# A change to a kernel

A Trainium2 kernel in raw Bass. Each change is traced through the code before it is run; then its result is given, and at the end why.

## The inputs

From the reference program:

~~~python
kernel_name = 'mk_seq_preln_d1_jaxref_r8_ab4b14'
~~~

The reference program's inputs, by name, type and shape:

~~~text
L0_attn_x: float32 [4, 1024, 128]
L0_attn_Wq: float32 [128, 128]
L0_attn_Wk: float32 [128, 128]
L0_attn_Wv: float32 [128, 128]
L0_attn_Wo: float32 [128, 128]
L0_attn_W_down_kv: float32 [128, 32]
L0_attn_W_up_k: float32 [32, 128]
L0_attn_W_up_v: float32 [32, 128]
L0_ffn_kernel: bfloat16 [128, 128]
L0_ffn_input_scale: float32 [1]
L0_ffn_kernel_scale: float32 [1]
L0_ffn_bias: bfloat16 [128]
~~~

## The kernel

This version passes the check below. Parts that the changes do not touch are left out, as marked.

~~~python
import concourse.bass as bass
from concourse import mybir
from contextlib import ExitStack
F32 = mybir.dt.float32
BF16 = mybir.dt.bfloat16
I32 = mybir.dt.int32
ALU = mybir.AluOpType
ACT = mybir.ActivationFunctionType
AX = mybir.AxisListType
B, S, D = 4, 1024, 128
H, HD = 16, 8
DL = 32
P = 128
NT = B * S // P
NB = S // P
HG = 4
G = H // HG
CH = 512
VW = HD + 1
SCALE = 1.0 / (float(D) ** 0.5 + 1e-8)
CLAMP = 10000.0
EPS = 1e-5
SCORE_BOUND = 40.0
VALUE_BOUND = 1e16
NORM_LIMIT = (SCORE_BOUND / SCALE) ** 2 / 1.02
PLUS, MINUS = range(2)
NEG, POS = range(2)
NAN_SCALE = 3.0e38 / (464.0 * 464.0)
OVER_464 = 7.333670881280613e+35
TABLE = 2 * S - P
PARTS = 3
PRODUCTS = 8
STAGED = 4
STORED = 3
KL = S // 2
KP = S - 2 * P
KN = 2 * KP
def key_cols(v, kc):
    at = KP + (kc - 2) * P if v == 1 else KL + kc * P if kc < 2 else (kc - 2) * P
    return slice(at, at + P)
PIECES = ("early keys", "early queries", "late keys", "late queries")
FIRST_PIECES = ("early queries -", "early keys -", "early queries +", "early keys", "late keys", "late queries")
def pieces_made(b, piece):
    if b == 0:
        return FIRST_PIECES.index(piece) + 1
    return len(FIRST_PIECES) + len(PIECES) * (b - 1) + PIECES.index(piece) + 1
def pieces_out(b, which):
    return 2 * b + (1 if b > 0 else 0)
RSQRT_MAGIC = float(0x5F3759DF)
UNITS = 2 * B
QUADS = UNITS * G * NB
SLOTS = 2 * QUADS
UNIT_QUADS = G * NB
STREAM = 2 * UNIT_QUADS
RING = 4
F32_GROUPS = 1
FIRST_ORDER = (0, 1, 2, 3, 4, 5, 6, 7)
SECOND_ORDER = (4, 5, 6, 7, 2, 3, 0, 1)
ORDERS = [tuple(4 * ((_qh + _i) % 2) + _i // 2 for _i in range(NB)) for _qh in range(2)]
WORK, PV = 7, 6
def place_of(quad):
    unit, rest = divmod(quad, UNIT_QUADS)
    g, i = divmod(rest, NB)
    return unit, g, (ORDERS[unit % 2] if quad >= 2 * NB else SECOND_ORDER if quad >= NB else FIRST_ORDER)[i]
def variant(quad):
    unit, _, kc = place_of(quad)
    r = kc - 4 * (unit % 2)
    if r < 0 or r > 3:
        return (PLUS if r < 0 else MINUS), None
    if r < 2:
        return PLUS, (0, (r + 1) * P, (1 - r) * P)
    return MINUS, (r * P, CH, 2 * P)
FIXED = [0]
for _s in range(SLOTS):
    FIXED.append(FIXED[-1] + (variant(_s // 2)[1] is not None))
FIRST_VALUES = 1
JOBS = [(FIRST_VALUES, "v", 0), (3, "v", 1), (10, "q", 1), (22, "n", 0)]
def is_shared(unit):
    return unit // 2 < B - 1
TAIL_ROWS = [34 if is_shared(_u) else 28 for _u in range(UNITS)]
TAIL_PRODUCTS = [36 if is_shared(_u) else 30 for _u in range(UNITS)]
for _u in range(1, UNITS):
    JOBS += [(_u * UNIT_QUADS + _q, _k, _u - 1) for _q, _k in (
        (14, "proj"), (TAIL_ROWS[_u], "xqT"), (TAIL_PRODUCTS[_u], "y"))]
for _b in range(B - 1):
    JOBS += [(_b * STREAM + _q, _k, 2 * (_b + 1) + _h) for _q, _k, _h in (
        (6 if _b else 14, "T", 0), (18, "T", 1), (22 if _b else 26, "k", 0), (26 if _b else 30, "k", 1),
        (30 if _b else 34, "q", 0), (38, "q", 1), (50, "v", 0), (54, "v", 1))]
    JOBS += [(_b * STREAM + 60, "n", _b + 1)]
JOBS += [(3 * STREAM + 18, "flags", 0), (3 * STREAM + 20, "flag", 0)]
JOBS += [((UNITS - 1) * UNIT_QUADS + _q, "turn", _g) for _g, _q in enumerate((12, 18, 26))]
JOBS.sort()
assert len({_q for _q, _, _ in JOBS}) == len(JOBS)
LOOPED_UNITS = 2 * B
JOB_ORDER = [(_k, _i) for _, _k, _i in JOBS] + [(_k, UNITS + _n) for _n in range(LOOPED_UNITS) for _k in ("proj", "xqT", "y")]
PE_SIDE = {_q: (_k, _i) for _q, _k, _i in JOBS}
DVE_SIDE = {_q + (_q > FIRST_VALUES): (_k, _i) for _q, _k, _i in JOBS}
def build(nc, x, wq, wkT, wvT, wo, wd, wuk, wuv, w8, s_in, s_k, bias, decay_rows, decay_table,
          const_cols, out, qt_dram, kt_dram, qp_dram, kp_dram):
    with ExitStack() as ctx:
        def sb(name, shape, dt=F32):
            return ctx.enter_context(nc.sbuf_tensor(name, shape, dt))
        def sem(name):
            return ctx.enter_context(nc.semaphore(name))
        X = sb("X", [P, 2, NB, D])
        xnT = sb("xnT", [P, S])
        qT = sb("qT", [P, S])
        kT = sb("kT", [P, S])
        Qs = sb("Qs", [P, G, 2, 2, 2, CH], BF16)
        Ks = sb("Ks", [P, G, 2, KN], BF16)
        parts = sb("parts", [P, 2, PARTS, S], BF16)
        sq = sb("sq", [P, 2, S])
# ... lines 113 to 116 left out
        V = sb("V", [P, NT, H, VW])
        probs = sb("probs", [P, RING, HG, CH])
        decay = sb("decay", [P, 2, S])
        pv_out = sb("pv_out", [P, 2, CH])
        o_raw = sb("o_raw", [P, 2, CH])
        den = sb("den", [P, 2, CH])
        rec = sb("rec", [P, 4 * HG])
        wide = den[:, UNITS % 2, :]
        OT = sb("OT", [P, 2, CH])
        X1 = sb("X1", [P, 2, CH])
# ... lines 127 to 173 left out
        ps = ctx.enter_context(nc.psum_tensor("ps", [P, 8, CH], F32))
        ps_all = ps[:, :, :].rearrange("p b n -> p (b n)")
        work, pv = ps[:, WORK, :], ps[:, PV, :]
# ... lines 177 to 196 left out
        xn_ready = [sem(f"xn_ready{h}") for h in range(2)]
        tr_ps = sem("tr_ps")
        xnT_ready = sem("xnT_ready")
# ... lines 200 to 226 left out
        moved = [sem(f"moved{i}") for i in range(2)]
        ot_ready = sem("ot_ready")
# ... lines 229 to 253 left out
        def halves(name, whole):
            return (sem(name), 1), (whole, UNITS)
# ... lines 256 to 262 left out
        LAST = UNITS - 1
        HALF = CH // 2
# ... lines 265 to 282 left out
        g_otr = sem("g_otr")
        def emptied(kind, i):
            if kind in ("T", "q", "k", "v"):
                return {"T": xnT_ready, "q": q_sb, "k": k_sb, "v": v_sb}[kind], i + 1
            if kind in ("proj", "xqT", "y"):
                return {"proj": x1_ready, "xqT": xqT_ready, "y": y_ready}[kind], i + 1
            return {"turn": turned, "n": tops_ready, "flags": oks_ready, "flag": flag_ready}[kind], i + 1
        first_rows, second_rows = slice(0, 4), slice(4, NB)
        block = ctx.enter_context(nc.Block())
        def rows(unit):
            return slice(unit * CH, (unit + 1) * CH)
        @block.sync
        def _(sp):
            x_t = x.rearrange("(t p) d -> p t d", p=P)
            def load_x(b):
                sp.dma_start(X[:, b % 2, :, :], x_t[:, b * NB:(b + 1) * NB, :]).then_inc(x_in[b], 16)
# ... lines 299 to 302 left out
            def spread_decay(half, count):
                cols = slice(half * CH, (half + 1) * CH)
                sp.dma_start(decay[:, :, cols], decay_rows.rearrange("o (a n) -> o a n", a=2)[:, :, cols]
                             .broadcast_to([P, 2, CH])).then_inc(count, 16)
# ... lines 307 to 317 left out
            def store_keys(b, piece, to, at):
                n = to.stop - to.start
                sp.wait_ge(parts_ready, pieces_made(b, piece))
                for j in range(STORED):
                    rows = slice(PARTS * j, min(PARTS * j + PARTS, PRODUCTS))
                    sp.dma_start(kp_dram[b, :, rows, to], parts[:, 0, j:j + 1, at:at + n]
                                 .broadcast_to([P, rows.stop - rows.start, n])).then_inc(parts_out[0], 16)
            def store_queries(b, piece, qh, signs=slice(0, 2)):
                sp.wait_ge(parts_ready, pieces_made(b, piece))
                cols = slice(signs.start * CH, signs.stop * CH)
                for j in range(STORED):
                    rows = slice(PARTS * j, min(PARTS * j + PARTS, PRODUCTS))
                    sp.dma_start(qp_dram[b, :, rows, qh * S + cols.start:qh * S + cols.stop],
                                 parts[:, 1, 0:rows.stop - rows.start, cols]).then_inc(parts_out[1], 16)
            def load_keys(b, g, cols, count):
                for i in range(2):
                    heads = slice(32 * i + HD * g, 32 * i + HD * g + HD)
                    k_rows = kp_dram[b].rearrange("(t p) r n -> p r t n", t=2)[heads, :, :, :]
                    sp.dma_start(Ks[64 * i:64 * i + 64, g, :, cols],
                                 k_rows.rearrange("d r t n -> (d r) t n")[:, :, cols]).then_inc(count, 16)
            def load_queries(b, g, halves, count):
                cols = slice(halves.start * S, halves.stop * S)
                for i in range(2):
                    heads = slice(32 * i + HD * g, 32 * i + HD * g + HD)
                    q_rows = qp_dram[b].rearrange("(t p) r n -> p r t n", t=2)[heads, :, :, :]
                    sp.dma_start(Qs[64 * i:64 * i + 64, g, :, halves, :, :].rearrange("p t h v n -> p t (h v n)"),
                                 q_rows.rearrange("d r t n -> (d r) t n")[:, :, cols]).then_inc(count, 16)
            def load_first_queries(g, v, count):
                for i in range(2):
                    heads = slice(32 * i + HD * g, 32 * i + HD * g + HD)
                    q_rows = qp_dram[0].rearrange("(t p) r n -> p r t n", t=2)[heads, :, :, :]
                    sp.dma_start(Qs[64 * i:64 * i + 64, g, :, 0, v, :],
                                 q_rows.rearrange("d r t n -> (d r) t n")[:, :, v * CH:(v + 1) * CH]).then_inc(count, 16)
            def stage(b, g):
                for which in range(2):
                    sp.wait_ge(parts_out[which], 16 * STORED * pieces_out(b + 1, which))
                load_keys(b, g, slice(0, KN), stage_in[g])
                load_queries(b, g, slice(0, 2), stage_in[g])
            def stage_first(b, g):
                for which in range(2):
                    sp.wait_ge(parts_out[which], 16 * STORED * (pieces_out(b, which) + 1))
                load_keys(b, g, early, stage_in[g])
                load_queries(b, g, slice(0, 1), stage_in[g])
            def stage_second(b, g):
                for which in range(2):
                    sp.wait_ge(parts_out[which], 16 * STORED * pieces_out(b + 1, which))
                load_keys(b, g, slice(0, KL), stage_late[g])
                load_queries(b, g, slice(1, 2), stage_late[g])
            def store_qk(b):
                cols = slice(b * S, (b + 1) * S)
                sp.wait_ge(k_sb, 2 * b + 2)
                sp.dma_start(kt_dram[:, cols], kT[:, :]).then_inc(kt_out, 16)
                sp.wait_ge(q_sb, 2 * b + 2)
                sp.dma_start(qt_dram[:, cols], qT[:, :]).then_inc(qt_out, 16)
            def load_x1(unit):
                if unit >= 2:
                    sp.wait_ge(stored[unit % 2], 16 * (unit // 2))
                order = "(p t) d -> p t d" if unit == LAST else "(t p) d -> p t d"
                sp.dma_start(X1[:, unit % 2, :].rearrange("p (t d) -> p t d", d=D),
                             x[rows(unit % UNITS), :].rearrange(order, p=P)).then_inc(x1_in[unit % 2], 16)
            def store_result(unit):
                sp.wait_ge(res_ready, unit + 1)
                sp.dma_start(out[rows(unit % UNITS), :].rearrange("(t p) d -> p t d", p=P),
                             X1[:, unit % 2, :].rearrange("p (t d) -> p t d", d=D)).then_inc(stored[unit % 2], 16)
            def gather(group):
                unit, g = divmod(group, G)
                sp.wait_ge(pv_copied, group + 1)
                for j in range(HG):
                    h = HG * j + g
                    sp.dma_start(den[HD * h:HD * h + HD, unit % 2, :],
                                 pv_out[32 * j + HD:32 * j + HD + 1, group % 2, :].rearrange("p (o n) -> p o n", o=1)
                                 .broadcast_to([1, HD, CH])).then_inc(moved[group % 2], 16)
                    sp.dma_start(o_raw[HD * h:HD * h + HD, unit % 2, :],
                                 pv_out[32 * j:32 * j + HD, group % 2, :]).then_inc(moved[group % 2], 16)
            early = slice(KL, KN)
            early_keys = (slice(KL, 2 * KL), slice(2 * KL, KN))
# ... lines 394 to 405 left out
            def late_pieces(g):
                if g == 0:
                    store_keys(0, "late keys", slice(0, KL), 0)
                    store_qk(0)
                    store_queries(0, "late queries", 1)
                elif g == 1:
                    for first in range(F32_GROUPS):
                        stage(0, first)
                    for later in range(F32_GROUPS, G):
                        load_keys(0, later, slice(0, KL), stage_late[later])
                        load_queries(0, later, slice(1, 2), stage_late[later])
            for unit in range(UNITS):
                b, qh = divmod(unit, 2)
                for g in range(G):
# ... lines 420 to 437 left out
                    if qh == 0 and g == (2 if b == 0 else 0) and b < B - 2:
                        sp.wait_ge(tr_ps, 2 * b + 2)
                        load_x(b + 2)
                    if qh == 1 and g == 0 and b < B - 1:
# ... lines 442 to 446 left out
            def store_last():
                for i in range(2):
                    sp.wait_ge(*res_halves[i])
                    sp.dma_start(out[rows(LAST), :].rearrange("(p t) d -> p (t d)", p=P)[:, piece_cols[i]],
                                 X1[:, LAST % 2, piece_cols[i]]
                                 ).then_inc((stored_half, stored[LAST % 2])[i], 16)
                sp.wait_ge(kt_out, 16 * B)
                sp.wait_ge(qt_out, 16 * B)
                sp.wait_ge(stored_half, 16)
                for i in range(2):
                    sp.wait_ge(stored[i], 16 * B)
# ... lines 458 to 476 left out
        def _(pool):
            steps = [0]
            def chain(ins):
                steps[0] += 1
                ins.then_inc(pool_step, 1)
                pool.wait_ge(pool_step, steps[0])
            nc.gpsimd.memset(V[:, :, :, HD:VW], 1.0).then_inc(v_ones, 1)
            def inverse_std(moments, r):
                var, y, y2 = [r[:, k, :] for k in range(3)]
                chain(nc.gpsimd.tensor_scalar(var, moments[:, :, 1], EPS, None, ALU.add))
                chain(nc.gpsimd.tensor_scalar(y.bitcast(I32), var.bitcast(I32), -0.5, RSQRT_MAGIC, ALU.mult, ALU.add))
                for _ in range(3):
                    chain(nc.gpsimd.tensor_tensor(y2, y, y, ALU.mult))
                    chain(nc.gpsimd.tensor_tensor(y2, y2, var, ALU.mult))
                    chain(nc.gpsimd.tensor_scalar(y2, y2, -0.5, 1.5, ALU.mult, ALU.add))
                    chain(nc.gpsimd.tensor_tensor(y, y, y2, ALU.mult))
            def normalise(b):
                pool.wait_ge(stats_ready, b + 1)
                inverse_std(mv, rs)
                for half in range(2):
                    tiles = slice(4 * half, 4 * half + 4)
                    x4 = X[:, b % 2, tiles, :]
                    mean = mv[:, tiles, 0:1].broadcast_to([P, 4, D])
                    istd = rs[:, 1, tiles].rearrange("p (t o) -> p t o", o=1).broadcast_to([P, 4, D])
                    chain(nc.gpsimd.tensor_tensor(x4, x4, mean, ALU.subtract))
                    nc.gpsimd.tensor_tensor(x4, x4, istd, ALU.mult).then_inc(xn_ready[half], 1)
            def decayed_keys(v, cols, at):
                n = cols.stop - cols.start
                chain(nc.gpsimd.tensor_tensor(rest[:, at:at + n], kT[:, cols], decay[:, 1 - v, cols], ALU.mult))
            def decayed_queries(qh):
                cols = slice(qh * CH, (qh + 1) * CH)
                q2 = qT[:, cols].rearrange("p (o n) -> p o n", o=1).broadcast_to([P, 2, CH])
                chain(nc.gpsimd.tensor_tensor(rest.rearrange("p (v n) -> p v n", v=2), q2, decay[:, :, cols], ALU.mult))
            def split(which, n, at):
                r = rest[:, 0:n]
                to = [parts[:, which, k, at:at + n] for k in range(PARTS)]
                chain(nc.gpsimd.tensor_copy(to[0], r))
                chain(nc.gpsimd.tensor_tensor(r, r, to[0], ALU.subtract))
                chain(nc.gpsimd.tensor_copy(to[1], r))
                chain(nc.gpsimd.tensor_tensor(to[2], r, to[1], ALU.subtract))
                pool.sem_inc(parts_ready, 1)
            def split_queries_of_first_group(v):
                r, q = sq[:, 1, v * CH:(v + 1) * CH], Q0[:, v, :]
                to = [parts[:, 1, k, v * CH:(v + 1) * CH] for k in range(PARTS)]
                chain(nc.gpsimd.tensor_copy(to[0], q))
                chain(nc.gpsimd.tensor_tensor(r, q, to[0], ALU.subtract))
                chain(nc.gpsimd.tensor_copy(to[1], r))
                chain(nc.gpsimd.tensor_tensor(to[2], r, to[1], ALU.subtract))
                pool.sem_inc(parts_ready, 1)
            def stored_before(b, which, more):
                pool.wait_ge(parts_out[which], 16 * STORED * (pieces_out(b, which) + more))
            def early_parts(b):
                pool.wait_ge(k_sb, 2 * b + 2)
                pool.wait_ge(n_ps, b)
                stored_before(b, 0, 0)
                decayed_keys(PLUS, slice(0, 2 * P), 0)
                decayed_keys(MINUS, slice(2 * P, S), 2 * P)
                split(0, S, 0)
                pool.wait_ge(q_sb, 2 * b + 1)
                stored_before(b, 1, 0)
                decayed_queries(0)
                split(1, S, 0)
            def late_keys(b):
                stored_before(b, 0, 1)
                decayed_keys(PLUS, slice(2 * P, KP), 0)
                split(0, KL, 0)
            def late_queries(b):
                pool.wait_ge(q_sb, 2 * b + 2)
                stored_before(b, 1, 2 if b == 0 else 1)
                decayed_queries(1)
                split(1, S, 0)
            def squares(b):
                nc.gpsimd.tensor_tensor(sq[:, 0, :], qT[:, :], qT[:, :], ALU.mult)
                nc.gpsimd.tensor_tensor(sq[:, 1, :], kT[:, :], kT[:, :], ALU.mult).then_inc(sq_ready, 1)
            def to_grid(unit):
                pool.wait_ge(magic_ready, unit + 1)
                chain(nc.gpsimd.tensor_tensor(xs[:, :], xs[:, :], magic[:, :], ALU.add))
                nc.gpsimd.tensor_tensor(xs[:, :], xs[:, :], magic[:, :], ALU.subtract).then_inc(rounded, 1)
            def rows_istd(unit):
                pool.wait_ge(moments_ready, unit + 1)
                inverse_std(mv2, rs2)
                pool.sem_inc(istd_ready, 1)
            def result(unit):
                own = X1[:, unit % 2, :]
                y3 = yb[:, :].rearrange("p (t d) -> p t d", d=D)
                pool.wait_ge(y_ready, unit + 1)
                chain(nc.gpsimd.tensor_tensor(y3, y3, bias_s[:, :].rearrange("p (o d) -> p o d", o=1)
                                              .broadcast_to([P, 4, D]), ALU.add))
                nc.gpsimd.tensor_tensor(own, own, yb[:, :], ALU.add).then_inc(res_ready, 1)
            pool.wait_ge(q0_ready, 2)
            split_queries_of_first_group(MINUS)
# ... lines 568 to 579 left out
            for b in range(B):
# ... lines 581 to 586 left out
                if b < B - 1:
# ... lines 588 to 592 left out
                    squares(b + 1)
                else:
                    result(2 * b - 1)
                rows_istd(2 * b)
                to_grid(2 * b)
            result(UNITS - 2)
            pool.wait_ge(flag_ready, 1)
            general = pool.value_load(flag[0:1, 0:1], min_val=0, max_val=1)
            with pool.If(general > 0):
                for unit in range(UNITS, 2 * UNITS):
                    rows_istd(unit)
                    to_grid(unit)
# ... lines 605 to 608 left out
        def _(act):
            act.dma_start(X[:, 0, 2:4, :], x.rearrange("(t p) d -> p t d", p=P)[:, 2:4, :]).then_inc(x_quarter[1], 16)
            act.dma_start(wkT_s[:, :], wkT[:, :]).then_inc(w_in, 16)
            act.dma_start(wvT_s[:, :], wvT[:, :]).then_inc(w_in, 16)
            for dst, src in ((wd_s, wd), (wuk_s, wuk), (wuv_s, wuv)):
                act.dma_start(dst[:, :], src[:, :]).then_inc(fold_in, 16)
            def deviation(n, moments, r):
                act.wait_ge(var_ready, n + 1)
                nc.scalar.activation(r[:, 0, :], moments[:, :, 1], ACT.Sqrt, bias=eps[:, :]).then_inc(std_ready, 1)
            act.wait_ge(tiles_clear, 1)
            nc.scalar.activation(unread[:, 0:1], ones[:, :], ACT.Sqrt)
            deviation(0, mv[:, first_rows, :], rs[:, :, first_rows])
            act.wait_ge(fold_pe, 1)
            nc.scalar.copy(wdown_T[:, :], ps[0:DL, 7, 0:D]).then_inc(fold_act, 1)
            deviation(1, mv[:, second_rows, :], rs[:, :, second_rows])
            act.wait_ge(tr_ps, 1)
            nc.scalar.copy(xnT[:, 0:CH], ps[:, 4, :]).then_inc(xnT_ready, 1)
            act.wait_ge(fold_pe, 2)
            nc.scalar.copy(wk_eff[:, :], ps[:, 3, 0:D]).then_inc(fold_act, 1)
            nc.scalar.copy(wv_eff[:, :], ps[:, 3, D:2 * D]).then_inc(fold_act, 1)
            nc.scalar.activation(unread[:, 1:2], ones[:, :], ACT.Exp, scale=SCALE)
            act.dma_start(wo_s[:, :], wo[:, :]).then_inc(late_in, 16)
            act.dma_start(w8_s[:, :], w8[:, :]).then_inc(late_in, 16)
            act.wait_ge(km0_ready, 2)
            nc.scalar.copy(kT[:, 0:CH], ps[:, 5, :]).then_inc(k_sb, 1)
            act.wait_ge(tr_ps, 2)
            nc.scalar.copy(xnT[:, CH:S], ps[:, 7, :]).then_inc(xnT_ready, 1)
            act.wait_ge(q0_ready, 2)
            nc.scalar.copy(qT[:, 0:CH], ps[:, 6, :]).then_inc(q_sb, 1)
            def second_keys():
                act.wait_ge(km0_ready, 3)
                nc.scalar.copy(kT[:, CH:S], ps[:, 6, :]).then_inc(k_sb, 1)
            for s in range(SLOTS):
                quad, jp = divmod(s, 2)
                if jp == 0 and quad >= RING:
                    act.wait_ge(pv_done, quad - RING + 1)
                if variant(quad)[1] is None:
                    act.wait_ge(qk_done, s + 1)
                else:
                    act.wait_ge(fixed, FIXED[s + 1])
                bank = 2 * (s % 3)
                nc.scalar.activation(probs[:, quad % RING, 2 * jp:2 * jp + 2, :].rearrange("p j n -> p (j n)"),
                                     ps_all[:, bank * CH:(bank + 2) * CH], ACT.Exp, scale=SCALE).then_inc(exp_done, 1)
                if s == 1:
                    second_keys()
            nc.scalar.activation(unread[:, 2:3], ones[:, :], ACT.Sqrt)
            act.wait_ge(flag_ready, 1)
            general = act.value_load(flag[0:1, 0:1], min_val=0, max_val=1)
            for half in range(2):
                act.wait_ge(back_ps, half + 1)
                nc.scalar.copy(OT[:, LAST % 2, half_cols[half]], ps[:, 2 + half, 0:HALF]).then_inc(ot_halves[half][0], 1)
            def last_steps():
                deviation(2, mv2, rs2)
# ... lines 662 to 677 left out
            with act.If(general > 0):
                last_steps()
                for b in range(B):
# ... lines 681 to 684 left out
                    for half in range(2):
                        act.wait_ge(g_otr, 2 * b + half + 1)
                        nc.scalar.copy(OT[:, half, :], ps[:, half, :]).then_inc(ot_ready, 1)
            with act.Else():
                last_steps()
        @block.tensor
        def _(pe):
            def keep_busy(times):
                for _ in range(times):
                    nc.tensor.matmul(ps[:, 0, :], xn2[:, 0:P], xn2[:, :], start=True, stop=True)
# ... lines 695 to 701 left out
            def transpose_x(n, bank):
                b, half = divmod(n, 2)
                pe.wait_ge(xn_ready[half], b + 1)
                for t in range(4):
                    last = nc.tensor.transpose(bank[:, t * P:(t + 1) * P], X[:, b % 2, 4 * half + t, :], eye[:, :])
                last.then_inc(tr_ps, 1)
            def project_k(n, bank):
                cols = slice(n % 2 * CH, n % 2 * CH + CH)
                pe.wait_ge(xnT_ready, n + 1)
                nc.tensor.matmul(bank, wk_eff[:, :], xnT[:, cols], start=True, stop=True).then_inc(k_ps, 1)
            def project_q(n, bank):
                cols = slice(n % 2 * CH, n % 2 * CH + CH)
                nc.tensor.matmul(bank, wq_s[:, :], xnT[:, cols], start=True, stop=True).then_inc(q_ps, 1)
            def project_v(n, bank):
                for t in range(4):
                    at = n % 2 * CH + t * P
                    last = nc.tensor.matmul(bank[:, t * P:(t + 1) * P], xnT[:, at:at + P], wv_eff[:, :],
                                            start=True, stop=True)
                last.then_inc(v_ps, 1)
            def head_norms(b, bank):
                pe.wait_ge(sq_ready, b + 1)
                for a in range(2):
                    for half in range(2):
                        at = 64 * a + 32 * half
                        last = nc.tensor.matmul(bank[at:at + 32, :], hsum, sq[:, a, half * CH:(half + 1) * CH],
                                                start=True, stop=True)
                last.then_inc(n_ps, 1)
            def turn_tops(bank):
                for a in range(2):
                    last = nc.tensor.transpose(bank[0:B, a * P:(a + 1) * P], tops[:, a, :], eye[:, :])
                last.then_inc(flags_ps, 1)
            def sum_oks(bank):
                nc.tensor.matmul(bank[0:1, 0:1], oks[:, 0:1], ones[:, :], start=True, stop=True).then_inc(flag_ps, 1)
            def project_o(unit, bank):
                pe.wait_ge(ot_ready, unit + 1)
                for t in range(4):
                    last = nc.tensor.matmul(bank[:, t * P:(t + 1) * P], OT[:, unit % 2, t * P:(t + 1) * P], wo_s[:, :],
                                            start=True, stop=True)
                last.then_inc(proj_ps, 1)
            def transpose_xq(unit):
                pe.wait_ge(xq_ready, unit + 1)
                for t in range(4):
                    last = nc.tensor.transpose(work16[:, t * P:(t + 1) * P], xn2[:, t * P:(t + 1) * P], eye16[:, :])
                last.then_inc(xqT_ps, 1)
            def multiply(unit, bank):
                pe.wait_ge(kq_ready, 1)
                for t in range(4):
                    last = nc.tensor.matmul(bank[:, t * P:(t + 1) * P], xqT[:, t * P:(t + 1) * P], kq[:, :],
                                            start=True, stop=True)
                last.then_inc(y_ps, 1)
            def turn_group(g, bank, tiles):
                for t in tiles:
                    last = nc.tensor.transpose(bank[:, t * P:t * P + 96 + VW],
                                               pv_out[0:96 + VW, (LAST * G + g) % 2, t * P:(t + 1) * P],
                                               eye[0:96 + VW, 0:96 + VW])
                last.then_inc(turn_ps, 1)
            def job(kind, i):
                n = JOB_ORDER.index((kind, i))
                if n > 0:
                    semaphore, value = emptied(*JOB_ORDER[n - 1])
                    pe.wait_ge(semaphore, value)
                if kind == "T":
# ... lines 764 to 791 left out
            pe.wait_ge(wq_in, 16)
            pe.wait_ge(xnT_ready, 1)
            project_q(0, ps[:, 6, :])
            pe.wait_ge(fold_act, 3)
            project_k(0, ps[:, 5, :])
            transpose_x(1, ps[:, 7, :])
            def second_keys():
                pe.wait_ge(q_sb, 1)
                project_k(1, ps[:, 6, :])
# ... lines 801 to 829 left out
            for quad in range(QUADS):
# ... lines 831 to 834 left out
                if in_f32:
                    pe.wait_ge(q0_ready, 1 + variant(quad)[0])
                    pe.wait_ge(km0_ready, 1 if kc < 2 else 2 if kc < 4 else 3)
                elif quad % NB == 0:
                    pe.wait_ge(stage_in[g], 16 * STAGED * (b + 1))
# ... lines 840 to 857 left out
                if quad in PE_SIDE and not both_first:
                    if quad == FIRST_VALUES:
                        pe.wait_ge(v_ones, 1)
                        pe.wait_ge(xnT_ready, 2)
                    job(*PE_SIDE[quad])
                if quad == 0:
# ... lines 864 to 937 left out
        def _(dve):
            steps = [0]
            def step(ins):
                steps[0] += 1
                ins.then_inc(dve_step, 1)
            def settle():
                dve.wait_ge(dve_step, steps[0])
            def invert_deviation(n, moments, r):
                t, y, var = [r[:, k, :] for k in range(3)]
                step(nc.vector.tensor_scalar(var, moments[:, :, 1], EPS, None, ALU.add))
                dve.wait_ge(std_ready, n + 1)
                step(nc.vector.reciprocal(y, t))
                settle()
                step(nc.vector.tensor_tensor(t, y, y, ALU.mult))
                settle()
                step(nc.vector.scalar_tensor_tensor(out=t, in0=t, scalar=-0.5, in1=var, op0=ALU.mult, op1=ALU.mult))
                settle()
                step(nc.vector.scalar_tensor_tensor(out=y, in0=t, scalar=1.5, in1=y, op0=ALU.add, op1=ALU.mult))
                settle()
            def tile_stats(b, tiles):
                for t in tiles:
                    step(nc.vector.bn_stats(stats[:, t, :], X[:, b % 2, t, :]))
            def tile_moments(tiles):
                settle()
                for t in tiles:
                    step(nc.vector.bn_aggr(mv[:, t, :], stats[:, t, :]))
# ... lines 964 to 966 left out
            nc.vector.memset(ones[:, :], 1.0).then_inc(tiles_clear, 1)
            def normalise_first(tiles):
                for t in tiles:
                    last = nc.vector.tensor_scalar(X[:, 0, t, :], X[:, 0, t, :], mv[:, t, 0:1], rs[:, 1, t:t + 1],
                                                   ALU.subtract, ALU.mult)
                return last
            for i in range(2):
                dve.wait_ge(x_quarter[i], 16)
                tile_stats(0, range(2 * i, 2 * i + 2))
            tile_moments(range(4))
            settle()
            dve.sem_inc(var_ready, 1)
            dve.wait_ge(x_in[0], 16)
            tile_stats(0, range(4, NB))
            invert_deviation(0, mv[:, first_rows, :], rs[:, :, first_rows])
            normalise_first(range(4)).then_inc(xn_ready[0], 1)
            tile_moments(range(4, NB))
            settle()
            dve.sem_inc(var_ready, 1)
            invert_deviation(1, mv[:, second_rows, :], rs[:, :, second_rows])
            dve.sem_inc(stats_ready, 1)
            normalise_first(range(4, 6))
            def first_keys(g, v, cols, src):
                return nc.vector.scalar_tensor_tensor(out=K0[:, g, cols], in0=src, scalar=rows_of[g],
                                                      in1=decay[:, 1 - v, cols], op0=ALU.mult, op1=ALU.mult)
            def first_queries(v, src):
                nc.vector.tensor_tensor(Q0[:, v, :], src, decay[:, v, 0:CH], ALU.mult).then_inc(q0_ready, 1)
            dve.wait_ge(decay_half, 16)
            dve.wait_ge(eye_in, 16)
            dve.wait_ge(q_ps, 1)
            first_queries(PLUS, ps[:, 6, :])
            normalise_first(range(6, NB)).then_inc(xn_ready[1], 1)
            dve.wait_ge(k_ps, 1)
            first_keys(0, PLUS, slice(0, 2 * P), ps[:, 5, 0:2 * P]).then_inc(km0_ready, 1)
            first_keys(0, MINUS, slice(2 * P, CH), ps[:, 5, 2 * P:CH]).then_inc(km0_ready, 1)
            first_queries(MINUS, ps[:, 6, :])
            dve.wait_ge(const_in, 16)
            def prepare_weights(i):
                w8f, w8m = xs[:, 0:D], magic[:, 0:D]
                if i == 0:
                    dve.wait_ge(late_in, 16 * 5)
                    step(nc.vector.reciprocal(rscales[:, :], scales[:, :]))
                    nc.vector.tensor_copy(eye16[:, :], eye[:, :])
                elif i == 1:
                    settle()
                    step(nc.vector.tensor_scalar(w8f, w8_s[:, :], rscales[:, 1:2], None, ALU.mult))
                    step(nc.vector.tensor_tensor(oscale[:, :], scales[:, 0:1], scales[:, 1:2], ALU.mult))
                elif i == 2:
                    settle()
                    step(nc.vector.tensor_scalar(w8m.bitcast(I32), w8f.bitcast(I32), 0x7F800000, None, ALU.bitwise_and))
                elif i == 3:
                    settle()
                    step(nc.vector.tensor_scalar(w8m, w8m, 2.0 ** -6, 1.5 * 2.0 ** 20, ALU.max, ALU.mult))
# ... lines 1020 to 1025 left out
                elif i == 6:
                    settle()
                    step(nc.vector.scalar_tensor_tensor(out=w8m, in0=w8f, scalar=NAN_SCALE, in1=w8f, op0=ALU.mult, op1=ALU.mult))
                else:
                    settle()
                    ins = nc.vector.scalar_tensor_tensor(out=kq[:, :], in0=w8m, scalar=0.0, in1=w8f, op0=ALU.mult, op1=ALU.add)
                    ins.then_inc(kq_ready, 1)
            def fix(s):
                quad = s // 2
                _, span = variant(quad)
                if span is None:
                    return
                lo, hi, at = span
                bank = 2 * (s % 3)
                own = ps[:, bank:bank + 2, lo:hi]
                factors = consts[:, at:at + hi - lo].rearrange("p (o n) -> p o n", o=1).broadcast_to([P, 2, hi - lo])
                dve.wait_ge(qk_done, s + 1)
                nc.vector.tensor_tensor(own, own, factors, ALU.mult).then_inc(fixed, 1)
            def copy_pv(group):
                dve.wait_ge(pv_done, NB * (group + 1))
                if group >= LAST * G + 2:
                    dve.wait_ge(turn_ps, group - LAST * G - 1)
                elif group >= 2:
                    dve.wait_ge(moved[group % 2], 16 * 2 * HG * (group // 2))
                if group >= LAST * G:
                    nc.vector.tensor_copy(pv_out[0:96 + VW, group % 2, :].rearrange("p (t n) -> p t n", t=4),
                                          pv_tiles).then_inc(pv_copied, 1)
                else:
                    nc.vector.tensor_copy(pv_out[0:96 + VW, group % 2, :], pv[0:96 + VW, :]).then_inc(pv_copied, 1)
            sum_cols = (slice(0, 192), slice(192, 384), slice(384, CH))
            def invert_sums(unit, i):
                if i == 0:
                    for parity in range(2):
                        dve.wait_ge(moved[parity], 16 * 2 * HG * 2 * (unit + 1))
                own = den[:, unit % 2, sum_cols[i]]
                step(nc.vector.reciprocal(own, own))
            def divide_by_sums(unit, cols):
                settle()
                return nc.vector.tensor_tensor(OT[:, unit % 2, cols], o_raw[:, unit % 2, cols], den[:, unit % 2, cols], ALU.mult)
            def residual(unit):
                own = X1[:, unit % 2, :]
                dve.wait_ge(x1_in[unit % 2], 16 * (unit // 2 + 1))
                dve.wait_ge(proj_ps, unit + 1)
                nc.vector.tensor_tensor(own, work, own, ALU.add).then_inc(x1_ready, 1)
            def row_stats(unit):
                dve.wait_ge(x1_ready, unit + 1)
                for t in range(4):
                    step(nc.vector.bn_stats(stats2[:, t, :], X1[:, unit % 2, t * D:(t + 1) * D]))
            def row_moments():
                settle()
                for t in range(4):
                    step(nc.vector.bn_aggr(mv2[:, t, :], stats2[:, t, :]))
                settle()
            def normalise_rows(unit, tiles):
                dve.wait_ge(istd_ready, unit + 1)
                for t in tiles:
                    step(nc.vector.tensor_scalar(xn2[:, t * D:(t + 1) * D], X1[:, unit % 2, t * D:(t + 1) * D],
                                                 mv2[:, t, 0:1], rs2[:, 1, t:t + 1], ALU.subtract, ALU.mult))
            def divide_rows():
                settle()
                step(nc.vector.tensor_scalar(xs[:, :], xn2[:, :], rscales[:, 0:1], None, ALU.mult))
            def grid_of_rows(i):
                settle()
                if i == 0:
                    step(nc.vector.tensor_scalar(magic[:, :].bitcast(I32), xs[:, :].bitcast(I32), 0x7F800000, None,
                                                 ALU.bitwise_and))
                else:
                    nc.vector.tensor_scalar(magic[:, :], magic[:, :], 2.0 ** -6, 1.5 * 2.0 ** 20, ALU.max,
                                            ALU.mult).then_inc(magic_ready, 1)
            def quantise(unit, i):
                if i == 0:
                    dve.wait_ge(rounded, unit + 1)
                    step(nc.vector.scalar_tensor_tensor(out=magic[:, :], in0=xs[:, :], scalar=NAN_SCALE, in1=xs[:, :],
                                                        op0=ALU.mult, op1=ALU.mult))
                else:
                    settle()
                    nc.vector.scalar_tensor_tensor(out=xn2[:, :], in0=magic[:, :], scalar=0.0, in1=xs[:, :], op0=ALU.mult,
                                                   op1=ALU.add).then_inc(xq_ready, 1)
            def divide_rows_by_sums(g, bank, tiles, count):
                rows = bank.rearrange("p (t j r) -> p t j r", t=4, j=HG)[:, tiles, :, 0:VW]
                n = tiles.stop - tiles.start
                dve.wait_ge(turn_ps, count)
                step(nc.vector.reciprocal(rec_tok[:, tiles, :], rows[:, :, :, HD]))
                settle()
                heads = o_tok[:, tiles, :].rearrange("p t (j g d) -> p t j g d", j=HG, g=G)[:, :, :, g, :]
                nc.vector.tensor_tensor(heads, rows[:, :, :, 0:HD],
                                        rec_tok[:, tiles, :].rearrange("p t (j o) -> p t j o", o=1)
                                        .broadcast_to([P, n, HG, HD]), ALU.mult).then_inc(turned, 1)
            def empty_work(kind, i):
                half = i % 2
                cols = slice(half * CH, (half + 1) * CH)
                if kind == "T":
                    dve.wait_ge(tr_ps, i + 1)
                    if half == 0:
                        dve.wait_ge(v_ps, i)
                    nc.vector.tensor_copy(xnT[:, cols], work).then_inc(xnT_ready, 1)
                elif kind == "k":
                    dve.wait_ge(k_ps, i + 1)
                    if half == 0:
                        dve.wait_ge(kt_out, 8 * i)
                        dve.wait_ge(sq_ready, i // 2)
                    nc.vector.tensor_copy(kT[:, cols], work).then_inc(k_sb, 1)
                elif kind == "q":
                    dve.wait_ge(q_ps, i + 1)
                    if half == 0:
                        dve.wait_ge(qt_out, 8 * i)
                        dve.wait_ge(parts_ready, pieces_made(i // 2 - 1, "late queries"))
                    nc.vector.tensor_copy(qT[:, cols], work).then_inc(q_sb, 1)
                elif kind == "v":
                    dve.wait_ge(v_ps, i + 1)
                    nc.vector.tensor_copy(V[:, 4 * i:4 * i + 4, :, 0:HD],
                                          work.rearrange("p (t h d) -> p t h d", t=4, h=H)).then_inc(v_sb, 1)
                elif kind == "n":
                    dve.wait_ge(n_ps, i + 1)
                    step(nc.vector.tensor_reduce(tops[:, 0, i:i + 1], work, AX.X, ALU.max))
                    nc.vector.tensor_reduce(tops[:, 1, i:i + 1], work, AX.X, ALU.add).then_inc(tops_ready, 1)
                elif kind == "flags":
                    judge()
# ... lines 1144 to 1147 left out
                elif kind == "turn":
                    divide_rows_by_sums(i, work, slice(0, 4), i + 1)
                elif kind == "proj":
                    residual(i)
                elif kind == "xqT":
                    dve.wait_ge(xqT_ps, i + 1)
                    nc.vector.tensor_copy(xqT[:, :], work16).then_inc(xqT_ready, 1)
                else:
                    dve.wait_ge(y_ps, i + 1)
                    dve.wait_ge(res_ready, i)
                    nc.vector.tensor_scalar(yb[:, :], work, oscale[:, 0:1], None, ALU.mult).then_inc(y_ready, 1)
            def judge():
                dve.wait_ge(flags_ps, 1)
# ... lines 1161 to 1171 left out
                step(nc.vector.tensor_reduce(oks[0:B, 3:4], tops_T[:, 0:32], AX.X, ALU.max))
                settle()
                step(nc.vector.tensor_scalar(oks[0:B, 3:4], oks[0:B, 3:4], NORM_LIMIT, None, ALU.is_le))
                settle()
                step(nc.vector.tensor_tensor(oks[0:B, 3:4], oks[0:B, 3:4], oks[0:B, 2:3], ALU.mult))
                settle()
                nc.vector.tensor_tensor(oks[0:B, 0:1], oks[0:B, 0:1], oks[0:B, 3:4], ALU.add).then_inc(oks_ready, 1)
            def prepare_rows(b, at):
                if b == 1:
                    tiles, moments = {5: range(4), 6: range(4, NB)}, 7
                else:
                    tiles, moments = {-13: range(4), -9: range(4, NB)}, -6
                if at in tiles:
                    dve.wait_ge(x_in[b], 16)
                    tile_stats(b, tiles[at])
                if at == moments:
                    dve.wait_ge(xn_ready[1], b)
                    tile_moments(range(NB))
                    settle()
                    dve.sem_inc(stats_ready, 1)
            def tail(unit, at, late):
                if at == 7:
                    invert_sums(unit, 0)
                elif at == 11:
                    invert_sums(unit, 1)
                elif at == 12:
                    step(divide_by_sums(unit, slice(0, sum_cols[1].stop)))
                elif at == 13:
                    invert_sums(unit, 2)
                    divide_by_sums(unit, sum_cols[2]).then_inc(ot_ready, 1)
                elif at == 15:
                    row_stats(unit)
                elif at == 17:
                    row_moments()
                    dve.sem_inc(moments_ready, 1)
                wait = 2 if late == 2 else 0
                if at == 21 + wait:
                    normalise_rows(unit, range(4))
                elif at == 22 + wait:
                    divide_rows()
                elif at == (26 if late == 2 else 23):
                    grid_of_rows(0)
                    grid_of_rows(1)
                elif at == 27 + wait:
                    quantise(unit, 0)
                if at == 27 + wait + (late > 0):
                    quantise(unit, 1)
            def lateness(unit):
                return 0 if not is_shared(unit) else 1 + unit % 2
            for quad in range(QUADS):
                unit, at = divmod(quad, UNIT_QUADS)
                b = unit // 2
                fix(2 * quad)
# ... lines 1225 to 1241 left out
            def finish(unit):
                residual(unit)
                for at in range(14, 28):
                    tail(unit, at, 0)
                empty_work("xqT", unit)
                empty_work("y", unit)
# ... lines 1248 to 1309 left out
            with dve.If(general > 0):
# ... lines 1311 to 1314 left out
                for b in range(B):
                    with dve.Fori(0, H) as h:
                        for t in range(NB):
# ... lines 1318 to 1333 left out
                            dve.wait_ge(g_o, n + 1)
                            nc.vector.reciprocal(oks[:, 5:6], ps[:, 4, HD:VW]).then_inc(g_step, 1)
                            dve.wait_ge(g_step, done + 4)
                            nc.vector.tensor_scalar(g_otok[:, bass.ds(t * D + h * HD, HD)], ps[:, 4, 0:HD],
# ... lines 1338 to 1343 left out
_INS = ['L0_attn_x', 'L0_attn_Wq', 'L0_attn_Wk', 'L0_attn_Wv', 'L0_attn_Wo', 'L0_attn_W_down_kv', 'L0_attn_W_up_k',
        'L0_attn_W_up_v', 'L0_ffn_kernel', 'L0_ffn_input_scale', 'L0_ffn_kernel_scale', 'L0_ffn_bias']
_TURNED = ('L0_attn_Wk', 'L0_attn_Wv')
# ... lines 1347 to 1360 left out
def kernel(**inputs):
# ... lines 1362 to 1375 left out
    args = [nc.dram_tensor(n, a.shape, mybir.dt.from_np(a.dtype), kind="ExternalInput").ap() for n, a in arrays.items()]
    out = nc.dram_tensor("out", (B * S, D), F32, kind="ExternalOutput").ap()
    qt_dram = nc.dram_tensor("qt_dram", (P, B * S), F32, kind="Internal").ap()
    kt_dram = nc.dram_tensor("kt_dram", (P, B * S), F32, kind="Internal").ap()
    qp_dram = nc.dram_tensor("qp_dram", (B, P, PRODUCTS, 2 * S), BF16, kind="Internal").ap()
    kp_dram = nc.dram_tensor("kp_dram", (B, P, PRODUCTS, KN), BF16, kind="Internal").ap()
# ... lines 1382 to 1385 left out
~~~

## The check

Each version is built for the chip and then run in the instruction-level simulator with its race detector on. The run must end, and the outputs must be finite and agree with the reference within bounds. A version can fail by a data race, a semaphore race, a deadlock, NaN or inf, wrong values, a read of memory that it has not written, or a refusal by the build. The simulator fills memory that was never written with NaN and refuses most reads of bytes that still belong to an earlier tile. The race detector takes semaphore waits and drains, with what follows from them, as order. Queue order serves between TensorE's matmuls and transposes, except in the row-tile case below; on another engine it does not order a compute instruction's write after an earlier compute instruction's read, whatever the distance. It also counts as data races, when nothing orders them, two engines on one PSUM bank and 32-partition quadrant, reads included; two matmuls from different row tiles of one tiling mode into one bank and quadrant; and two Pool instructions in which different Q7 cores both read or both write the same 16 partitions, the cores being counted from each operand's start partition. A wait on an engine's compute instruction covers its earlier compute instructions. Most reads of SBUF or PSUM bytes last written under another tensor's name are refused, padding included.

## Change 1, to the kernel above

~~~diff
--- before.py
+++ after.py
@@ -629,10 +629,10 @@
             nc.scalar.activation(unread[:, 1:2], ones[:, :], ACT.Exp, scale=SCALE)
             act.dma_start(wo_s[:, :], wo[:, :]).then_inc(late_in, 16)
             act.dma_start(w8_s[:, :], w8[:, :]).then_inc(late_in, 16)
+            act.wait_ge(tr_ps, 2)
+            nc.scalar.copy(xnT[:, CH:S], ps[:, 7, :]).then_inc(xnT_ready, 1)
             act.wait_ge(km0_ready, 2)
             nc.scalar.copy(kT[:, 0:CH], ps[:, 5, :]).then_inc(k_sb, 1)
-            act.wait_ge(tr_ps, 2)
-            nc.scalar.copy(xnT[:, CH:S], ps[:, 7, :]).then_inc(xnT_ready, 1)
             act.wait_ge(q0_ready, 2)
             nc.scalar.copy(qT[:, 0:CH], ps[:, 6, :]).then_inc(q_sb, 1)
             def second_keys():
@@ -985,7 +985,7 @@
             dve.sem_inc(var_ready, 1)
             invert_deviation(1, mv[:, second_rows, :], rs[:, :, second_rows])
             dve.sem_inc(stats_ready, 1)
-            normalise_first(range(4, 6))
+            normalise_first(range(4, NB)).then_inc(xn_ready[1], 1)
             def first_keys(g, v, cols, src):
                 return nc.vector.scalar_tensor_tensor(out=K0[:, g, cols], in0=src, scalar=rows_of[g],
                                                       in1=decay[:, 1 - v, cols], op0=ALU.mult, op1=ALU.mult)
@@ -995,7 +995,6 @@
             dve.wait_ge(eye_in, 16)
             dve.wait_ge(q_ps, 1)
             first_queries(PLUS, ps[:, 6, :])
-            normalise_first(range(6, NB)).then_inc(xn_ready[1], 1)
             dve.wait_ge(k_ps, 1)
             first_keys(0, PLUS, slice(0, 2 * P), ps[:, 5, 0:2 * P]).then_inc(km0_ready, 1)
             first_keys(0, MINUS, slice(2 * P, CH), ps[:, 5, 2 * P:CH]).then_inc(km0_ready, 1)
@@ -1052,16 +1051,19 @@
                                           pv_tiles).then_inc(pv_copied, 1)
                 else:
                     nc.vector.tensor_copy(pv_out[0:96 + VW, group % 2, :], pv[0:96 + VW, :]).then_inc(pv_copied, 1)
-            sum_cols = (slice(0, 192), slice(192, 384), slice(384, CH))
-            def invert_sums(unit, i):
-                if i == 0:
-                    for parity in range(2):
-                        dve.wait_ge(moved[parity], 16 * 2 * HG * 2 * (unit + 1))
-                own = den[:, unit % 2, sum_cols[i]]
-                step(nc.vector.reciprocal(own, own))
-            def divide_by_sums(unit, cols):
-                settle()
-                return nc.vector.tensor_tensor(OT[:, unit % 2, cols], o_raw[:, unit % 2, cols], den[:, unit % 2, cols], ALU.mult)
+            first_sums = {9: slice(0, 144), 11: slice(144, 400), 13: slice(400, CH)}
+            later_sums = {7: slice(0, 256), 11: slice(256, CH)}
+            def invert_sums(unit, at):
+                columns = later_sums if unit > 0 else first_sums
+                if at in columns:
+                    if at == min(columns):
+                        for parity in range(2):
+                            dve.wait_ge(moved[parity], 16 * 2 * HG * 2 * (unit + 1))
+                        dve.wait_ge(*emptied(*JOB_ORDER[JOB_ORDER.index(("proj", unit)) - 1]))
+                    step(nc.vector.reciprocal(work[:, columns[at]], den[:, unit % 2, columns[at]]))
+                if at == (12 if unit > 0 else 13):
+                    settle()
+                    nc.vector.tensor_tensor(OT[:, unit % 2, :], o_raw[:, unit % 2, :], work, ALU.mult).then_inc(ot_ready, 1)
             def residual(unit):
                 own = X1[:, unit % 2, :]
                 dve.wait_ge(x1_in[unit % 2], 16 * (unit // 2 + 1))
@@ -1190,15 +1192,8 @@
                     settle()
                     dve.sem_inc(stats_ready, 1)
             def tail(unit, at, late):
-                if at == 7:
-                    invert_sums(unit, 0)
-                elif at == 11:
-                    invert_sums(unit, 1)
-                elif at == 12:
-                    step(divide_by_sums(unit, slice(0, sum_cols[1].stop)))
-                elif at == 13:
-                    invert_sums(unit, 2)
-                    divide_by_sums(unit, sum_cols[2]).then_inc(ot_ready, 1)
+                if 7 <= at <= 13:
+                    invert_sums(unit, at)
                 elif at == 15:
                     row_stats(unit)
                 elif at == 17:
~~~

### Trace

1. Hunks in order.
 - ACT prologue: the copy of `ps[:, 7, :]` to `xnT[:, CH:S]` (wait `tr_ps` 2, inc `xnT_ready`) moves ahead of the `km0_ready` wait and the `kT[:, 0:CH]` copy.
 - DVE prologue: `normalise_first(range(4, 6))` becomes `range(4, NB)` and increments `xn_ready[1]`.
 - DVE prologue: `normalise_first(range(6, NB))` after the first `first_queries` goes.
 - DVE tail: reciprocals go from in-place `den` to `work` (PSUM bank 7), at `at` 9/11/13 for unit 0 and 7/11 for later units. There is a new wait on `emptied(...)` of the job before `("proj", unit)`, and one multiply into `OT`.
 - `tail`: dispatches `7 <= at <= 13` to `invert_sums(unit, at)`.

2. ACT order. Does waiting for `tr_ps` 2 before the `kT` copy close a cycle? PE issues `project_q(0)`, `project_k(0)`, then `transpose_x(1, ps[:, 7, :])`, which needs `xn_ready[1] >= 1`. DVE now gives that before its `q_ps` wait. Its inputs are `mv` and `rs`, ended by the `settle()` in `invert_deviation(1, ...)`. PE needs `xnT_ready` 1 and `fold_act` 3, both from earlier ACT lines. No cycle appears.

3. Did anyone use `xnT_ready >= 2` as proof that ACT had read bank 5? It covered the `kT` copy before and does not now. PE's `second_keys` waits `q_sb` 1, and the `qT` copy still follows the `kT` copy on ACT, so that wait covers the bank 5 read. The call site of `second_keys` is left out. Bank 6 is protected too: ACT waits `q0_ready` 2 before `q_sb`, so both DVE reads are over. Bank 7 for the first values job needs `xnT_ready` 2, which is the bank 7 copy itself.

4. Removed `normalise_first(range(6, NB))`: it carried only the `xn_ready[1]` increment, now moved earlier. There is still one increment. `eye` is already needed by `transpose_x(0)`. The PE wait for it lies in left-out lines, but the order of the first transpose is untouched.

5. Operands. The reciprocal writes fp32 to PSUM from SBUF `den`, which is legal for VectorE. The multiply reads `o_raw` in SBUF and `work` in PSUM, so only one input is in PSUM; the Trainium skill's PSUM page allows at most one. Columns 0:144, 144:400, 400:512 and 0:256, 256:512 each cover 512. `settle()` precedes the multiply. The `moved` value is 16*2*4*2*(unit+1) = 256*(unit+1), as before, and is waited at `min(columns)`.

6. Bank 7 is shared with the jobs. UNIT_QUADS = 4*8 = 32 and STREAM = 64. Tail of unit 0 runs in quads 32..63. Nearby jobs are `("q", 3)` at PE quad 38 (DVE 39, `at` 7) and `("proj", 0)` at 46. `JOB_ORDER` before `("proj", 0)` is `("q", 3)`, so `emptied` gives `(q_sb, 4)`. DVE produced that at `at` 7, and the wait is at 9. The reciprocals fall between, and PE's `project_o` waits `ot_ready` 1 before it overwrites. This trip holds.

7. Middle trip: tail of unit 1, in unit 2 (quads 64..95). `xqT` of unit 0 is at 66, `y` at 68, `("T", 4)` at 70 (DVE 71, `at` 7) and `("proj", 1)` at 78. The wait is `xnT_ready >= 5`, at `at` 7. Could the tail run before `empty_work` inside the same quad, so that DVE waits on itself? The loop body is left out. However, `row_stats` at `at` 15 waits `x1_ready >= unit + 1`, and `residual` runs as the emptying of `proj`, DVE side 79, also `at` 15. The unchanged tail could not have run if `empty_work` followed `tail` in a quad. So emptying comes first and the wait is met.

8. Tail of unit 5, in unit 6 (quads 192..223). There are no `T` jobs, because `range(B - 1)` ends at b = 2. `xqT` and `y` of unit 4 are at 5*32+34 = 194 and 5*32+36 = 196 (DVE 197, `at` 5). `("proj", 5)` is at 206. The wait is `y_ready >= 5`, already given at `at` 5. It holds.

9. Last trip: tail of unit 6, in unit 7 (quads 224..255). `JOBS += [((UNITS - 1) * UNIT_QUADS + _q, "turn", _g) for _g, _q in enumerate((12, 18, 26))]` puts `("turn", 0)` at 236, and `("proj", 6)` is at 7*32+14 = 238. After the sort, the entry directly before `("proj", 6)` is `("turn", 0)`. So `emptied("turn", 0)` is `(turned, 1)`. For unit 6 the first key of `later_sums` is 7, so DVE executes `wait_ge(turned, 1)` at quad 231.

10. Can `turned` reach 1 by then? Its printed increment is at the end of `divide_rows_by_sums`, a DVE instruction. It is called from `empty_work("turn", 0)` at DVE quad 236+1 = 237, which is `at` 13. That lies behind the blocked wait on the same queue.
 Could a left-out `last_unit` path divide earlier? Turn 0 reads `pv_out` of group LAST*G + 0 = 28. `copy_pv(28)` waits `pv_done >= 8*29 = 232`, so quad 231's value product must have finished. The copy itself is a DVE instruction, and `turn_group` and the division follow it. For the wait at quad 231 to be met, DVE would have had to copy and divide a group whose eighth product is quad 231 before its tail of that quad, while PE's turn job stands at 236.
 PE at 236 is itself out of reach: slots 2*quad+... need `fixed` and `exp_done` progress. Unit 7 has `fix` work for kc 4..7, so a DVE stopped at 231 stops ACT's `fixed` waits and PE with it. No printed line gives `turned` earlier.

11. Could the tail of unit 6 bypass `invert_sums`? `("proj", 6)` needs `ot_ready >= 7`. The printed increment of `ot_ready` on the DVE path is only inside `invert_sums`, and `finish` starts at `at` 14. The call is needed.
 If the wait were absent, bank 7 would have a second trouble: `turn` at PE 236 is written near the multiply at `at` 12 (quad 236), with no `ot_ready` wait printed for `turn`. The deadlock comes first.

12. Weighing. The prologue reordering closes, and the operands are legal. Units 0..5 find their preceding job already emptied. For unit 6 the preceding job is `turn` 0, emptied by DVE six quads after DVE waits for it. This is a self-wait on every schedule, and Pool, ACT, PE and SP then starve behind DVE. The forecast is a hang near quad 231.

Verdict before the run: it deadlocks (chance of passing: 5 in 100).

### Result

The version deadlocked.

~~~text
DeadlockException: Deadlock detected!
simulate(): machine quiescent with 34 timeline(s) still parked — deadlock:
  core 0 I-1367: parked on SemWait { wait: SyncWait { sync_type: semaphore, id: 170, ant_name: Some("moments_ready"), wait_mode: sem_ge_imm, wait_value: Some(7), wait_reg: None }, receive_overhead_ns: 35 }
  core 0 I-2913: parked on SemWait { wait: SyncWait { sync_type: semaphore, id: 157, ant_name: Some("fixed"), wait_mode: sem_ge_imm, wait_value: Some(233), wait_reg: None }, receive_overhead_ns: 8 }
[cut]
~~~

## Trying a fix

Steps 9 and 10 found this: `moments_ready` 7 is Pool's `rows_istd(6)`, and `fixed` 233 belongs to slot 464, quad 232, just past DVE's stop; the rest is cut. Unit 6 needs sums outside `work`, since skipping only the wait leaves `turn` 0 racing there. SBUF `den` serves.

~~~diff
--- before.py
+++ after.py
@@ -1056,13 +1056,15 @@
             def invert_sums(unit, at):
                 columns = later_sums if unit > 0 else first_sums
+                sums = den[:, unit % 2, :] if unit == LAST - 1 else work
                 if at in columns:
                     if at == min(columns):
                         for parity in range(2):
                             dve.wait_ge(moved[parity], 16 * 2 * HG * 2 * (unit + 1))
-                        dve.wait_ge(*emptied(*JOB_ORDER[JOB_ORDER.index(("proj", unit)) - 1]))
-                    step(nc.vector.reciprocal(work[:, columns[at]], den[:, unit % 2, columns[at]]))
+                        if unit != LAST - 1:
+                            dve.wait_ge(*emptied(*JOB_ORDER[JOB_ORDER.index(("proj", unit)) - 1]))
+                    step(nc.vector.reciprocal(sums[:, columns[at]], den[:, unit % 2, columns[at]]))
                 if at == (12 if unit > 0 else 13):
                     settle()
-                    nc.vector.tensor_tensor(OT[:, unit % 2, :], o_raw[:, unit % 2, :], work, ALU.mult).then_inc(ot_ready, 1)
+                    nc.vector.tensor_tensor(OT[:, unit % 2, :], o_raw[:, unit % 2, :], sums, ALU.mult).then_inc(ot_ready, 1)
             def residual(unit):
                 own = X1[:, unit % 2, :]
~~~

Unit 6 now inverts `den[:, 0, :]` in place after both `moved` waits and touches no PSUM bank, so the wait for `turned` is not needed and `turn` 0 has bank 7 to itself. `settle()` orders both reciprocals before the multiply. Units 0 to 5 keep `work` and their wait. The remaining risk is a left-out use of `wide`, which aliases the same `den` half, or a later fault hidden by the hang; the original also inverted there in place. Chance of passing: 88 in 100.

The patched version passed the check.

The run confirms that with `den` for unit 6 the simulator ends within bounds and finds no race; the patched version was not run on a chip. This cures the fault: the self-wait is gone for unit 6, whose sums no longer use bank 7. It gives up the `work` form there, while units 0 to 5 keep it. That skipping only the wait would race was not run, and rests partly on left-out lines of the `turn` job. That unit 6 "needs" sums outside `work` is therefore too strong: `den` is one cure. No hunk was tested alone.

## Why change 1 failed

The rule comes from the code: an in-order queue cannot pass a wait that only its own later instruction satisfies. Before the change the tail inverted `den` in SBUF, so it needed no claim on bank 7 and no wait for the job listed before `proj`; `turn` 0 could stand ahead of `("proj", 6)` harmlessly. A chip would hang too (not run).

The trace in hindsight. The forecast was right, and steps 9 and 10 decided it.

Step 4 says the removed line "carried only the `xn_ready[1]` increment"; it also normalised tiles 6 and 7, now inside `range(4, NB)`.

Step 12's "Units 0..5" had trips for 0, 1 and 5 only. The jobs before `proj` for units 2, 3 and 4 are emptied at DVE quads 103, 135 and 167, each `at` 7, and hold.

Step 7 inferred the left-out loop order, and step 10 allowed for a left-out `last_unit`. The deadlock bears out step 10, and the patched version's pass supports step 7. The second trouble of step 11 cannot arise in the patched version, where unit 6 keeps its sums in `den`.

To carry over. When a wait is computed from a job list's predecessor, evaluate it for every unit, the last with its extra jobs especially, and check that the increment does not depend, directly or through another engine, on a later instruction of the waiting engine.
